# A change to a kernel

A Trainium2 kernel in raw Bass. Each change is traced through the code before it is run; then its result is given, and at the end why.

## The inputs

From the reference program:

~~~python
kernel_name = 'mk_macaron_d1_jaxref_r4_d1dc18'
~~~

The reference program's inputs, by name, type and shape:

~~~text
L0_attn_x: float32 [16, 512, 256]
L0_attn_Wq: float32 [256, 256]
L0_attn_bq: float32 [256]
L0_attn_Wk: float32 [256, 256]
L0_attn_bk: float32 [256]
L0_attn_Wv: float32 [256, 256]
L0_attn_bv: float32 [256]
L0_attn_Wo: float32 [256, 256]
L0_attn_bo: float32 [256]
L0_ffn_sim_matrix: float32 [256, 16]
L0_ffn_gates: float32 [16]
L0_ffn_q_proj: float32 [16, 256, 64]
L0_ffn_k_proj: float32 [16, 256, 64]
L0_ffn_v_proj: float32 [16, 256, 64]
L0_ffn_o_proj: float32 [16, 64, 256]
~~~

## The kernel

This version passes the check below. Parts that the changes do not touch are left out, as marked.

~~~python
from contextlib import ExitStack
import concourse.bass as bass
from concourse import mybir
F32 = mybir.dt.float32
ALU = mybir.AluOpType
ACT = mybir.ActivationFunctionType
ds = bass.ds
P = 128
NB, T, D = 16, 512, 256
KC = D // P
TPB = T // P
TILES = NB * TPB
H, HD = 16, D // 16
HG = 4
GROUPS = H // HG
STEPS = NB * GROUPS
UNITS = HG * TPB
E, ED = 16, 64
QKV = 3 * ED
TOPK = 31
ROUNDS = (TOPK + 7) // 8
LAST = TOPK - 8 * (ROUNDS - 1) - 1
SLOTS = 16
RING = 8
TOP_LAG, EXP_LAG, MASK_LAG, OUT_LAG, PV_LAG, CTX_LAG = 3, 4, 5, 6, 7, 8
RINGE = 4
LAG_B = 5
LAG_A = 5
RINGX = 10
CHUNKS = E // 2
CTXW = HG * (HD + 1)
BIG = 3.0e38
MASKED = -1.0e30
START = {"a": 3, "b": 0}
BANK = {
    "ctxT": (-1, 2), "x": (0, 1), "hT": (2, 2), "lg": (3, 1),
    "ch0": (8, 1), "ch1": (8, 2), "ch2": (9, 1), "ch3": (9, 2), "ch4": (10, 1), "ch5": (10, 2), "ch6": (11, 1),
    "ch7": (11, 2), "qkT": (13, 1), "sc": (13, 2), "pT": (16, 2), "pv": (17, 1), "mixT0": (18, 1),
    "mixT1": (18, 2), "y": (19, 1), "xn": (21, 2),
}
ONLY_A, ONLY_B = ("ctxT", "x"), ("xn",)
def fill(job, key, t, last=False):
    keys = [k for k in BANK if k not in (ONLY_B if job == "a" else ONLY_A)]
    def time(k):
        return 2 * BANK[k][0] + BANK[k][1]
    own = keys.index(key)
    after = 0 if last else sum(time(k) + 2 * SLOTS < time(key) for k in keys)
    still = 0 if isinstance(t, int) and t == 0 else sum(time(k) - 2 * SLOTS > time(key) for k in keys)
    return t * len(keys) + (own + after - still)
def fills(job):
    return TILES * (len(BANK) - len(ONLY_B if job == "a" else ONLY_A))
def build(nc, x, wqk, bqk, wv, bv, wo, bo, sim, gates, wf, wof, out):
    with ExitStack() as ctx:
        def sb(name, *shape):
            return ctx.enter_context(nc.sbuf_tensor(name, list(shape), F32))
        def bank(name):
            return ctx.enter_context(nc.psum_tensor(name, [P, 512], F32))
        def sem(name):
            return ctx.enter_context(nc.semaphore(name))
        ident = sb("ident", P, P)
        ident2 = sb("ident2", P, P)
        ones = sb("ones", P, P)
        minus_half = sb("minus_half", P, E)
        minus_one = sb("minus_one", P, E)
        simg = sb("simg", P, E)
        maskw = sb("maskw", P, (2 * TPB - 1) * P)
        wo_sb = sb("wo_sb", P, KC, D)
        bo_row = sb("bo_row", 1, D)
        wf_sb = sb("wf_sb", P, KC, E * QKV)
        wof_sb = sb("wof_sb", P, E * ED // P, D)
        simn = sb("simn", P, KC, E)
        simsq = sb("simsq", P, KC, E)
        simr = sb("simr", P, E)
        gate_row = sb("gate_row", 1, 4, E)
        sig = sb("sig", P, E)
        wqk_cur = sb("wqk_cur", P, 2 * KC, P)
        bqk_cur = sb("bqk_cur", P, 2)
# ... lines 78 to 81 left out
        QT = sb("QT", P, T)
        KT = sb("KT", P, T)
        VT = sb("VT", HG * HD, T)
        V1 = sb("V1", P, TPB, HG, 2 * HD)
        cT = sb("cT", P, P)
        S = sb("S", P, RING, T)
        W = sb("W", P, 2, T)
        M8 = sb("M8", P, RING, 8 * ROUNDS)
        NM = sb("NM", P, RING, 1)
        MK = sb("MK", P, T)
        EX = sb("EX", P, RINGE, T)
# ... lines 93 to 98 left out
        class Job:
            def __init__(self, n):
# ... lines 101 to 145 left out
                self.mixT = sb(f"mixT_{n}", P, E * ED // P, P)
        jobs = {n: Job(n) for n in "ab"}
        for n, J in jobs.items():
            J.F = bank(f"pF{n}")
            J.sem = {k: sem(f"{k}_{n}") for k in (
                "full", "read",
                "x_in", "x_sum", "x_mean", "x_sq", "x_eps", "x_rstd", "x_bias", "h_norm", "h_sq", "h_guard",
                "h_rinv", "lg", "lg_top", "lg_pair", "lg_repl", "gate", "gate_exp", "gate_em", "gate_sum",
                "gate_rec", "rw", "qkv_add", "qk_ready", "v_ready", "sc_max", "sc_nmax", "sc_exp",
                "sc_rec", "rw_sum", "mix")}
        jobs["a"].sem.update({k: sem(k) for k in ("ctx_rec", "ctx_norm", "out_st")})
        jobs["b"].sem.update({k: sem(k) for k in ("y_mean", "y_sq", "y_eps", "y_rstd", "y_bias", "xn_norm")})
        y = sb("y", P, D)
        smy = sb("smy", P, 1)
# ... lines 160 to 163 left out
        vex = sb("vex", P, 1)
        xn = sb("xn", P, D)
        pS = [bank("pS0"), bank("pS1")]
        pT = [bank("pT0"), bank("pT1")]
        pO = bank("pO")
        pG = bank("pG")
# ... lines 170 to 199 left out
        PASSES = 2 * ROUNDS - 1
        TH = 8 * (ROUNDS - 1) + LAST
        block = ctx.enter_context(nc.Block())
        def wait(eng, s, v):
            if not isinstance(v, int) or v > 0:
                eng.wait_ge(s, v)
        def held(eng, *counts):
            for s, v in counts:
                wait(eng, s, v)
            eng.sem_inc(s_passed[eng.engine], 1)
# ... lines 210 to 230 left out
        def both(a, b, j):
            out = []
            for n, (t, before) in (("a", a), ("b", b)):
                if before is not None:
                    out.append((jobs[n], before, j - START[n] + SLOTS, t is None))
                if t is not None:
                    out.append((jobs[n], t, j - START[n], False))
            return out
        def masked(eng, s, l):
            if l < 0:
                s, l = s - 1, l + UNITS
            if isinstance(s, int) and s < 0:
                return
            if l % HG == HG - 1:
                wait(eng, s_prd, s * TPB + (l // HG + 1))
            else:
                wait(eng, s_pr, s * (UNITS - TPB) + (l // HG * (HG - 1) + l % HG + 1))
        def lagged(s, j, lag, attn, prev):
            if (j >= lag and not attn) or (j < lag and not prev):
                return None
            return s * UNITS + (j - lag)
        x_t = x.rearrange("b (n p) d -> (b n) p d", p=P)
        out_t = out.rearrange("b (n p) d -> (b n) p d", p=P)
        LOADS = 6
        @block.sync
        def _(sp):
            sp.dma_start(simn[:], sim.rearrange("(c p) e -> p c e", p=P)).then_inc(s_ld, 16)
            sp.dma_start(gate_row[:, 0, :], gates).then_inc(s_ld, 16)
            sp.dma_start(jobs["b"].x[:, 0:D], x_t[0]).then_inc(jobs["b"].sem["x_in"], 16)
            sp.dma_start(wf_sb[:], wf).then_inc(s_ld, 16)
            sp.dma_start(wof_sb[:], wof).then_inc(s_ld, 16)
            sp.dma_start(wo_sb[:], wo).then_inc(s_ld, 16)
            sp.dma_start(bo_row[:], bo).then_inc(s_ld, 16)
            def step(sp, s, attn, prev, a, b, nx):
                if nx is not None:
# ... lines 266 to 277 left out
                    last = isinstance(s, int) and s >= STEPS - LAG_B or (
                        s is not None and not isinstance(s, int) and s.min_val >= STEPS - LAG_B)
                    sp.wait_ge(jobs["b"].sem["read"],
                               fills("b") if last else fill("b", "xn", nb * TPB + TPB - 1) + 1)
                    sp.dma_start(xnT[:], xnT_all[:, ds((nb % 2) * KC * T, KC * T)]
                                 .rearrange("p (c t) -> p c t", c=KC)).then_inc(s_xc, 16)
                t, before = b
                if t is not None:
                    J = jobs["b"]
                    if before is not None:
                        sp.wait_ge(J.sem["full"], fill("b", "y", before) + 1)
                    sp.dma_start(J.x[:, ds((t + 1) % 2 * D, D)], x_t[ds((t + 1) % TILES, 1)]
                                 .rearrange("a p d -> (a p) d")).then_inc(J.sem["x_in"], 16)
                t, before = a
                if before is not None:
                    J = jobs["a"]
                    sp.wait_ge(J.sem["read"], fill("a", "y", before, t is None) + 1)
                    sp.dma_start(out_t[ds(before, 1)].rearrange("a p d -> (a p) d"), y[:]
                                 ).then_inc(J.sem["out_st"], 16)
            emit(sp, step)
            sp.wait_ge(jobs["a"].sem["out_st"], 16 * TILES)
            sp.wait_ge(jobs["b"].sem["x_in"], 16 * (TILES + 1))
        @block.tensor
        def _(pe):
            pe.wait_ge(s_ld, 16 * LOADS)
            pe.wait_ge(s_cst, 3)
            pe.wait_ge(s_simsq, 1)
            for c in range(KC):
                mm = nc.tensor.matmul(pG[:, 0:E], ones[:], simsq[:, c, :], start=c == 0, stop=c == KC - 1)
            mm.then_inc(s_simps, 1)
            pe.wait_ge(s_grec, 1)
            nc.tensor.matmul(pO[:, 0:E], ones[0:1, :], gate_row[:, 3, :], start=True, stop=True).then_inc(s_gps, 1)
            pe.wait_ge(s_simr, 1)
            pe.wait_ge(s_sig, 1)
            pe.wait_ge(s_simn, 1)
            pe.wait_ge(s_ini, 4)
            def x_add(F, two, src, t, ring):
                return nc.tensor.matmul(F[:, 0:D], (ident2 if two else ident)[:], src[:, ds((t % ring) * D, D)],
                                        start=False, stop=True)
            def ffn(J, t, r, part, last):
                q = J.sem
                F = J.F
                key = [k for k in BANK if BANK[k] == (r, part) and k not in (ONLY_B if J.n == "a" else ONLY_A)]
                if not key:
                    return
                key = key[0]
                ready = {"ctxT": ("ctx_norm", t + 1), "hT": ("h_norm", t + 1), "qkT": ("qk_ready", t + 1),
                         "pT": ("sc_exp", t + 1), "pv": ("v_ready", t + 1), "mixT0": ("mix", t + 1),
                         "xn": ("xn_norm", t + 1), "x": ("read", None), "y": ("read", None)}.get(key)
                waits = []
                if ready and ready[1] is not None:
                    waits.append((q[ready[0]], ready[1]))
                if key == "x":
                    waits.append((jobs["b"].sem["read"], fill("b", "y", t) + 1))
                waits.append((q["read"], fill(J.n, key, t, last)))
                if key == "qkT":
                    held(pe, *waits)
                else:
                    for w in waits:
                        wait(pe, *w)
                if key == "ctxT":
                    cn = ctxn[:].rearrange("p g h d -> p (g h d)")
                    for c in range(KC):
                        mm = nc.tensor.transpose(F[:, c * P:(c + 1) * P], cn[:, c * P:(c + 1) * P], ident[:])
                if key == "x":
                    for c in range(KC):
                        nc.tensor.matmul(F[:, 0:D], ctxT[:, c, :], wo_sb[:, c, :], start=c == 0, stop=False)
                    nc.tensor.matmul(F[:, 0:D], ones[0:1, :], bo_row[:], start=False, stop=False)
                    mm = x_add(F, False, x1r, t, RINGX)
                if key == "hT":
                    for c in range(KC):
                        mm = nc.tensor.transpose(F[:, c * P:(c + 1) * P], J.h[:, c * P:(c + 1) * P], ident[:])
                if key == "lg":
                    for c in range(KC):
                        mm = nc.tensor.matmul(F[:, 0:E], J.hT[:, c, :], simn[:, c, :], start=c == 0,
                                              stop=c == KC - 1)
                if key[:2] == "ch":
                    w = 2 * QKV
                    at = int(key[2:]) * w
                    for c in range(KC):
                        mm = nc.tensor.matmul(F[:, 0:w], J.hT[:, c, :], wf_sb[:, c, at:at + w],
                                              start=c == 0, stop=c == KC - 1)
                if key == "qkT":
                    for c in range(2):
                        mm = nc.tensor.transpose(F[0:ED, c * P:(c + 1) * P], J.qk[:, c * ED:(c + 1) * ED], ident[:])
                if key == "sc":
                    nc.tensor.matmul(F[:, :], J.qT[0:ED, :], J.kT[0:ED, :], start=True, stop=False)
                    mm = nc.tensor.matmul(F[:, :], ident[:], maskw[:, ds((TPB - 1 - t % TPB) * P, T)],
                                          start=False, stop=True)
                if key == "pT":
                    for c in range(TPB):
                        mm = nc.tensor.transpose(F[:, c * P:(c + 1) * P], J.Pf[:, c * P:(c + 1) * P], ident[:])
                if key == "pv":
                    for c in range(TPB):
                        mm = nc.tensor.matmul(F[:, 0:ED], J.PTf[:, c * P:(c + 1) * P], J.vall[:, c, :],
# ... lines 373 to 378 left out
                if key == "y":
                    for c in range(E * ED // P):
                        nc.tensor.matmul(F[:, 0:D], J.mixT[:, c, :], wof_sb[:, c, :], start=c == 0, stop=False)
                    mm = x_add(F, True, J.x, t, 2)
                if key == "xn":
                    for c in range(KC):
                        mm = nc.tensor.transpose(F[:, c * P:(c + 1) * P], xn[:, c * P:(c + 1) * P], ident[:])
                mm.then_inc(q["full"], 1)
            def step(pe, s, attn, prev, a, b, nx):
                for j in range(SLOTS):
# ... lines 389 to 405 left out
                    if u is not None:
# ... lines 407 to 409 left out
                        for c in range(TPB):
                            mm = nc.tensor.transpose(pT[lj % 2][:, c * P:(c + 1) * P],
                                                     EX[:, lj % RINGE, c * P:(c + 1) * P], ident[:])
                        mm.then_inc(s_pt, 1)
# ... lines 414 to 443 left out
                        pe.wait_ge(s_w, 64 * (nx + 1))
                        pe.wait_ge(s_xc, 16 * (nx + 1))
                        if attn:
                            pe.wait_ge(s_ve, s + 1)
                        for c in range(KC):
                            mm = nc.tensor.matmul(pG[:, :], wqk_cur[:, c, :], xnT[:, c, :], start=c == 0,
                                                  stop=c == KC - 1)
                        mm.then_inc(s_qp, 1)
                    if nx is not None and j == 15:
                        pe.wait_ge(s_qe, nx + 1)
                        for c in range(KC):
                            mm = nc.tensor.matmul(pG[:, :], wqk_cur[:, KC + c, :], xnT[:, c, :], start=c == 0,
                                                  stop=c == KC - 1)
                        mm.then_inc(s_kp, 1)
            emit(pe, step)
        @block.scalar
        def _(act):
            act.wait_ge(s_ld, 16 * LOADS)
            nc.scalar.activation(gate_row[:, 1, :], gate_row[:, 0, :], ACT.Exp, scale=-1.0).then_inc(s_gexp, 1)
            act.wait_ge(s_gps, 1)
            nc.scalar.copy(sig[:], pO[:, 0:E]).then_inc(s_sig, 1)
            def ffn(J, t, r, part, last):
                q = J.sem
                F = J.F
                x_now = J.x[:, ds((t % 2) * D, D)]
                if J.n == "b" and (r, part) == (0, 1):
                    held(act, (q["x_in"], (t + 1) * 16))
                    nc.scalar.activation(J.junk[:], x_now, ACT.Copy, accum_out=J.sm[:]).then_inc(q["x_sum"], 1)
                if (r, part) == (1, 1):
                    held(act, (q["x_mean"], t + 1))
                    nc.scalar.activation(J.junk[:], x_now, ACT.Square, bias=J.mn[:], accum_out=J.vs[:]
                                         ).then_inc(q["x_sq"], 1)
                if (r, part) == (2, 1):
                    held(act, (q["x_bias"], t + 1))
                    nc.scalar.activation(J.h[:], x_now, ACT.Identity, scale=J.rstd[:], bias=J.nmr[:]
                                         ).then_inc(q["h_norm"], 1)
                    act.wait_ge(q["h_norm"], t + 1)
                    nc.scalar.activation(J.junk[:], J.h[:], ACT.Square, accum_out=J.ss[:]).then_inc(q["h_sq"], 1)
                if (r, part) == (6, 1):
                    act.wait_ge(q["gate"], 7 * t + 7)
                    nc.scalar.activation(J.eg[:], J.RL[:], ACT.Exp, bias=J.nv[:]).then_inc(q["gate_exp"], 1)
                if (r, part) == (7, 1):
                    act.wait_ge(q["gate_em"], t + 1)
                    nc.scalar.activation(J.junk[:, 0:E], J.em[:], ACT.Copy, accum_out=J.gs[:]
                                         ).then_inc(q["gate_sum"], 1)
                if (r, part) == (16, 1):
                    act.wait_ge(q["sc_nmax"], t + 1)
                    nc.scalar.activation(J.Pf[:], J.Sr[:], ACT.Exp, bias=J.nm[:], scale=ED ** -0.5,
                                         accum_out=J.rs[:]).then_inc(q["sc_exp"], 1)
                if J.n == "b" and (r, part) == (20, 1):
                    held(act, (q["y_mean"], t + 1))
                    nc.scalar.activation(J.junk[:], x1r[:, ds((t % RINGX) * D, D)], ACT.Square, bias=mny[:],
                                         accum_out=vsy[:]).then_inc(q["y_sq"], 1)
                if J.n == "b" and (r, part) == (21, 1):
                    held(act, (q["y_bias"], t + 1))
                    nc.scalar.activation(xn[:], x1r[:, ds((t % RINGX) * D, D)], ACT.Identity, scale=rstdx[:],
                                         bias=nmrx[:]).then_inc(q["xn_norm"], 1)
                key = [k for k in BANK if BANK[k] == (r, part) and k not in (ONLY_B if J.n == "a" else ONLY_A)]
                if not key:
                    return
                key = key[0]
                waits = [(q["full"], fill(J.n, key, t, last) + 1)]
                if key == "lg":
                    waits.append((q["h_rinv"], t + 1))
                if key == "ch0":
                    waits.append((q["rw"], t + 1))
                if key == "y" and J.n == "a":
                    waits.append((q["out_st"], t * 16))
                if key == "xn" and (not isinstance(t, int) and t.min_val >= LAG_B or isinstance(t, int) and
                                    t >= LAG_B):
                    waits.append((s_xc, (t - LAG_B + 1) * 16))
                held(act, *waits) if key in ("x", "y", "xn") else [wait(act, *w) for w in waits]
                two = F[:, 0:D].rearrange("p (c t) -> p c t", c=KC)
                if key == "ctxT":
                    ins = nc.scalar.copy(ctxT[:], two)
                if key == "x":
                    ins = nc.scalar.activation(x_now, F[:, 0:D], ACT.Copy, accum_out=J.sm[:])
                if key == "hT":
                    ins = nc.scalar.copy(J.hT[:], two)
                if key == "lg":
                    ins = nc.scalar.activation(J.Lr[:], F[:, 0:E], ACT.Copy, scale=J.rinv[:])
                if key[:2] == "ch":
                    for k in range(2):
                        e = 2 * int(key[2:]) + k
                        ins = nc.scalar.activation(J.MX[:, e, :], F[:, k * QKV:(k + 1) * QKV], ACT.Copy,
                                                   scale=J.rw[:, e:e + 1])
                if key == "qkT":
                    nc.scalar.copy(J.qT[0:ED, :], F[0:ED, 0:P])
                    ins = nc.scalar.copy(J.kT[0:ED, ds((t % TPB) * P, P)], F[0:ED, P:2 * P])
                if key == "sc":
                    ins = nc.scalar.copy(J.Sr[:], F[:])
                if key == "pT":
                    ins = nc.scalar.copy(J.PTf[:], F[:])
                if key == "pv":
                    ins = nc.scalar.copy(J.att[:], F[:, 0:ED])
                if key[:4] == "mixT":
                    k = 4 * int(key[4:])
                    ins = nc.scalar.copy(J.mixT[:, k:k + 4, :], F[:].rearrange("p (c t) -> p c t", c=4))
                if key == "y":
                    if J.n == "a":
                        ins = nc.scalar.activation(y[:], F[:, 0:D], ACT.Copy, scale=0.5)
                    else:
                        ins = nc.scalar.activation(x1r[:, ds((t % RINGX) * D, D)], F[:, 0:D], ACT.Copy,
                                                   scale=0.5, accum_out=smy[:])
                if key == "xn":
                    off = ((t // TPB) % 2) * (KC * T) + (t % TPB) * P
                    for c in range(KC):
                        ins = nc.scalar.copy(xnT_all[:, ds(off + c * T, P)], F[:, c * P:(c + 1) * P])
                ins.then_inc(q["read"], 1)
            def step(act, s, attn, prev, a, b, nx):
                for j in range(SLOTS):
# ... lines 555 to 566 left out
                    if lagged(s, j, CTX_LAG, attn, prev) is not None and (j - CTX_LAG) % HG == HG - 1:
                        lq = (j - CTX_LAG) % SLOTS // HG
                        ls = s if j >= CTX_LAG else s - 1
                        if not isinstance(ls, int) and ls.min_val >= LAG_A or isinstance(ls, int) and ls >= LAG_A:
                            act.wait_ge(jobs["a"].sem["ctx_norm"], ls - LAG_A + 1)
                        act.wait_ge(s_ot, ls * TPB + lq + 1)
                        nc.scalar.copy(ctxr[:, ds((ls // GROUPS) % 2, 1), ds(ls % GROUPS, 1),
# ... lines 574 to 579 left out
                    if u is not None:
                        lj = (j - OUT_LAG) % SLOTS
                        act.wait_ge(s_pt, u + 1)
                        wait(act, s_pv, u - 1)
                        nc.scalar.copy(PTs[:, lj % 2, :], pT[lj % 2][:]).then_inc(s_pe, 1)
                    for J, t, r, last in both(a, b, j):
                        ffn(J, t, r, 2, last)
# ... lines 587 to 606 left out
                        nc.scalar.activation(KT[:], pG[:], ACT.Identity, bias=bqk_cur[:, 1:2]).then_inc(s_ke, 1)
            emit(act, step)
        @block.vector
        def _(dve):
            nc.vector.memset(V1[:], 0.0).then_inc(s_ini, 1)
            dve.wait_ge(s_ini, 1)
            nc.vector.memset(V1[:, :, :, HD:HD + 1], 1.0)
            for n in "ab":
                J = jobs[n]
                nc.vector.memset(J.mr8[:], BIG)
                nc.vector.memset(J.kT[:], 0.0)
                ins = nc.vector.memset(J.vall[:], 0.0)
                ins.then_inc(s_ini, 1)
            dve.wait_ge(s_ld, 16 * LOADS)
            nc.vector.tensor_tensor(simsq[:], simn[:], simn[:], ALU.mult).then_inc(s_simsq, 1)
            dve.wait_ge(s_gexp, 1)
            nc.vector.tensor_scalar(gate_row[:, 2, :], gate_row[:, 1, :], 1.0, None, ALU.add).then_inc(s_gadd, 1)
            dve.wait_ge(s_gadd, 1)
            nc.vector.reciprocal(gate_row[:, 3, :], gate_row[:, 2, :]).then_inc(s_grec, 1)
            dve.wait_ge(s_simps, 1)
            nc.vector.tensor_scalar(simg[:], pG[:, 0:E], 1e-24, None, ALU.max).then_inc(s_simg, 1)
            dve.wait_ge(s_simr, 1)
            for c in range(KC):
                ins = nc.vector.tensor_tensor(simn[:, c, :], simn[:, c, :], simr[:], ALU.mult)
            ins.then_inc(s_simn, 1)
            dve.wait_ge(s_ini, 3)
            nc.vector.memset(M8[:], 0.0).then_inc(s_ini, 1)
            dve.wait_ge(s_ini, 4)
            dve.wait_ge(s_cst, 3)
            nc.vector.memset(M8[:], 0.0).then_inc(s_const, 1)
            dve.wait_ge(s_sig, 1)
            def ffn(J, t, r, last):
                q = J.sem
                if J.n == "a" and r == -3:
                    held(dve, (s_o, (t // TPB) * (GROUPS * TPB) + GROUPS * TPB))
                    nc.vector.reciprocal(crec[:], ctxr[:, ds((t // TPB) % 2, 1), :, ds((t % TPB) * CTXW, CTXW)]
                                         .rearrange("p a g (h e) -> p (a g) h e", h=HG)[:, :, :, HD]
                                         ).then_inc(q["ctx_rec"], 1)
                if r == 4:
                    wait(dve, q["read"], fill(J.n, "lg", t) + 1)
                    nc.vector.tensor_tensor(J.L[:], J.Lr[:], sig[:], ALU.subtract).then_inc(q["lg"], 1)
                    held(dve, (q["lg"], t + 1))
                    nc.vector.max(J.v8[:], J.L[:]).then_inc(q["lg_top"], 1)
                    dve.wait_ge(q["lg_top"], t + 1)
                    nc.vector.tensor_copy(J.mr8[:, 0:2], J.v8[:, 0:2]).then_inc(q["lg_pair"], 1)
                    held(dve, (q["lg_pair"], t + 1))
                    nc.vector.match_replace(J.R[:], J.mr8[:], J.L[:], -BIG).then_inc(q["lg_repl"], 1)
                if r == 14:
                    held(dve, (q["read"], fill(J.n, "sc", t) + 1))
                    nc.vector.reduce_max(J.mxr[:], J.Sr[:], axis=mybir.AxisListType.X).then_inc(q["sc_max"], 1)
            def keep(s, j, attn, prev):
                v = lagged(s, j, MASK_LAG + 1, attn, prev)
                l = (j - MASK_LAG - 1) % SLOTS
                if v is None or l % HG != HG - 1:
                    return
                dve.wait_ge(s_ex, v + 1)
                nc.vector.scalar_tensor_tensor(
                    out=EX[:, l % RINGE, :], in0=S[:, l % RING, :], scalar=M8[:, l % RING, TH:TH + 1],
                    in1=EX[:, l % RINGE, :], op0=ALU.is_ge, op1=ALU.mult).then_inc(s_prd, 1)
            def step(dve, s, attn, prev, a, b, nx):
                for j in range(SLOTS):
                    u = lagged(s, j, TOP_LAG, attn, prev)
                    if j % 2 == 1:
                        if u is None and prev and j < MASK_LAG + 1:
                            dve.wait_ge(s_tk, s * UNITS * PASSES)
                        keep(s, j, attn, prev)
                    if u is not None and j % 2 == 1:
                        done = u * PASSES
                        r0 = (j - TOP_LAG) % RING
                        src = [S[:, r0 + i, :] for i in range(2)]
                        for k in range(PASSES):
                            if k == 2:
                                dve.wait_ge(s_tk, done + 2)
                                nc.vector.tensor_scalar(NM[:, r0:r0 + 2, 0], M8[:, r0:r0 + 2, 0], -HD ** -0.5, None,
                                                        ALU.mult).then_inc(s_nm, 1)
                            for i in range(2):
                                m = M8[:, r0 + i, k // 2 * 8:k // 2 * 8 + 8]
                                if k == 0:
                                    held(dve, (s_ev, u + i + 1))
                                else:
                                    held(dve, (s_tk, done + 2 * k + i - 1))
                                if k % 2 == 0:
                                    nc.vector.max(m, src[i]).then_inc(s_tk, 1)
                                else:
                                    to = W[:, i, :]
                                    nc.vector.match_replace(to, m, src[i], -BIG).then_inc(s_tk, 1)
# ... lines 693 to 697 left out
        def _(pool):
            nc.gpsimd.memset(ident[:], 0.0).then_inc(s_cst, 1)
            nc.gpsimd.memset(ones[:], 1.0)
            nc.gpsimd.memset(minus_half[:], -0.5)
            nc.gpsimd.memset(minus_one[:], -1.0)
            nc.gpsimd.memset(maskw[:], 0.0).then_inc(s_cst, 1)
            pool.wait_ge(s_cst, 2)
            nc.gpsimd.affine_select(out=maskw[:], in_=maskw[:], compare_op=ALU.is_ge, fill=MASKED,
                                    base=(TPB - 1) * P, pattern=[[-1, (2 * TPB - 1) * P]], channel_multiplier=1)
            nc.gpsimd.affine_select(out=ident2[:], in_=ident[:], compare_op=ALU.not_equal, fill=2.0, base=0,
                                    pattern=[[-1, P]], channel_multiplier=1)
            nc.gpsimd.affine_select(out=ident[:], in_=ident[:], compare_op=ALU.not_equal, fill=1.0, base=0,
                                    pattern=[[-1, P]], channel_multiplier=1).then_inc(s_cst, 1)
            pool.wait_ge(s_cst, 3)
            pool.wait_ge(s_simg, 1)
            nc.gpsimd.tensor_tensor(simr[:], simg[:], minus_half[:], ALU.pow).then_inc(s_simr, 1)
            def rstd(src, v1, v2, op1, op2, guarded, out, src_ready, guard_ready, out_ready, t):
                held(pool, (src_ready, t + 1))
                ops = (op1,) if op2 is None else (op1, op2)
                nc.gpsimd.tensor_scalar(guarded[:], src[:], v1, v2, *ops).then_inc(guard_ready, 1)
                pool.wait_ge(guard_ready, t + 1)
                nc.gpsimd.tensor_tensor(out[:], guarded[:], minus_half[:, 0:1], ALU.pow).then_inc(out_ready, 1)
            def ffn(J, t, r, last):
                q = J.sem
                if J.n == "a" and r == -2:
                    held(pool, (q["ctx_rec"], t + 1))
                    c = ctxr[:, ds((t // TPB) % 2, 1), :, ds((t % TPB) * CTXW, CTXW)].rearrange(
                        "p a g (h e) -> p (a g) h e", h=HG)
                    nc.gpsimd.tensor_tensor(ctxn[:], c[:, :, :, 0:HD],
                                            crec[:].unsqueeze(3).broadcast_to([P, GROUPS, HG, HD]),
                                            ALU.mult).then_inc(q["ctx_norm"], 1)
                if r == 0:
                    held(pool, (q["x_sum"], t + 1) if J.n == "b" else (q["read"], fill("a", "x", t) + 1))
                    nc.gpsimd.tensor_scalar(J.mn[:], J.sm[:], -1.0 / D, None, ALU.mult).then_inc(q["x_mean"], 1)
                if r == 1:
                    rstd(J.vs, 1.0 / D, 1e-5, ALU.mult, ALU.add, J.ve, J.rstd, q["x_sq"], q["x_eps"],
                         q["x_rstd"], t)
                    held(pool, (q["x_rstd"], t + 1))
                    nc.gpsimd.tensor_scalar(J.nmr[:], J.mn[:], J.rstd[:], None, ALU.mult).then_inc(q["x_bias"], 1)
                if r == 2:
                    rstd(J.ss, 1e-24, None, ALU.max, None, J.ve, J.rinv, q["h_sq"], q["h_guard"], q["h_rinv"], t)
                if r == 5:
                    g = q["gate"]
                    pool.wait_ge(q["lg_repl"], t + 1)
                    nc.gpsimd.tensor_tensor(J.fb[:], J.R[:], J.L[:], ALU.subtract).then_inc(g, 1)
                    nc.gpsimd.tensor_scalar(J.na[:], J.v8[:, 0:1], 0.0, None, ALU.is_le).then_inc(g, 1)
                    nc.gpsimd.tensor_scalar(J.pos[:], J.L[:], 0.0, None, ALU.is_gt).then_inc(g, 1)
                    nc.gpsimd.tensor_scalar(J.RL[:], J.L[:], 0.0, None, ALU.max).then_inc(g, 1)
                    nc.gpsimd.tensor_scalar(J.nv[:], J.v8[:, 0:1], 0.0, -1.0, ALU.max, ALU.mult).then_inc(g, 1)
                    held(pool, (g, 7 * t + 5))
                    nc.gpsimd.tensor_scalar(J.fb2[:], J.fb[:], 0.0, J.na[:], ALU.is_lt, ALU.mult).then_inc(g, 1)
                    pool.wait_ge(g, 7 * t + 6)
                    nc.gpsimd.tensor_tensor(J.mk[:], J.fb2[:], J.pos[:], ALU.add).then_inc(g, 1)
                if r == 6:
                    pool.wait_ge(q["gate"], 7 * t + 7)
                    pool.wait_ge(q["gate_exp"], t + 1)
                    nc.gpsimd.tensor_tensor(J.em[:], J.eg[:], J.mk[:], ALU.mult).then_inc(q["gate_em"], 1)
                if r == 7:
                    pool.wait_ge(q["gate_sum"], t + 1)
                    nc.gpsimd.tensor_tensor(J.rgs[:], J.gs[:], minus_one[:, 0:1], ALU.pow).then_inc(q["gate_rec"], 1)
                    held(pool, (q["gate_rec"], t + 1))
                    nc.gpsimd.tensor_scalar(J.rw[:], J.em[:], J.rgs[:], None, ALU.mult).then_inc(q["rw"], 1)
                if r in (10, 11, 12):
                    k = r - 9
                    pool.wait_ge(q["read"], fill(J.n, f"ch{2 * k + 1}", t) + 1)
                    if k > 1:
                        pool.wait_ge(q["qkv_add"], 4 * t + k - 1)
                    nc.gpsimd.tensor_tensor(J.MX[:, 0:4, :], J.MX[:, 0:4, :], J.MX[:, 4 * k:4 * k + 4, :], ALU.add
                                            ).then_inc(q["qkv_add"], 1)
                if r == 12:
                    pool.wait_ge(q["qkv_add"], 4 * t + 3)
                    nc.gpsimd.tensor_tensor(J.MX[:, 0:2, :], J.MX[:, 0:2, :], J.MX[:, 2:4, :], ALU.add
                                            ).then_inc(q["qkv_add"], 1)
                    pool.wait_ge(q["qkv_add"], 4 * t + 4)
                    nc.gpsimd.tensor_tensor(J.qk[:], J.MX[:, 0, 0:2 * ED], J.MX[:, 1, 0:2 * ED], ALU.add
                                            ).then_inc(q["qk_ready"], 1)
                    nc.gpsimd.tensor_tensor(J.vall[:, ds(t % TPB, 1), :].rearrange("p a d -> p (a d)"),
                                            J.MX[:, 0, 2 * ED:QKV], J.MX[:, 1, 2 * ED:QKV], ALU.add
                                            ).then_inc(q["v_ready"], 1)
                if r == 15:
                    held(pool, (q["sc_max"], t + 1))
                    nc.gpsimd.tensor_scalar(J.nm[:], J.mxr[:], -ED ** -0.5, None, ALU.mult).then_inc(q["sc_nmax"], 1)
                if r == 16:
                    pool.wait_ge(q["sc_exp"], t + 1)
                    nc.gpsimd.tensor_tensor(J.rrs[:], J.rs[:], minus_one[:, 0:1], ALU.pow).then_inc(q["sc_rec"], 1)
                    held(pool, (q["sc_rec"], t + 1))
                    nc.gpsimd.tensor_scalar(J.rwn[:], J.rw[:], J.rrs[:], None, ALU.mult).then_inc(q["rw_sum"], 1)
                if r == 17:
                    pool.wait_ge(q["read"], fill(J.n, "pv", t, last) + 1)
                    pool.wait_ge(q["rw_sum"], t + 1)
                    nc.gpsimd.tensor_tensor(J.mix[:], J.att[:].unsqueeze(1).broadcast_to([P, E, ED]),
                                            J.rwn[:].unsqueeze(2).broadcast_to([P, E, ED]), ALU.mult
                                            ).then_inc(q["mix"], 1)
                if J.n == "b" and r == 19:
                    held(pool, (q["read"], fill("b", "y", t, last) + 1))
                    nc.gpsimd.tensor_scalar(mny[:], smy[:], -1.0 / D, None, ALU.mult).then_inc(q["y_mean"], 1)
                if J.n == "b" and r == 20:
                    rstd(vsy, 1.0 / D, 1e-5, ALU.mult, ALU.add, vex, rstdx, q["y_sq"], q["y_eps"], q["y_rstd"], t)
                    held(pool, (q["y_rstd"], t + 1))
                    nc.gpsimd.tensor_scalar(nmrx[:], mny[:], rstdx[:], None, ALU.mult).then_inc(q["y_bias"], 1)
            def step(pool, s, attn, prev, a, b, nx):
                for j in range(SLOTS):
                    u = lagged(s, j, MASK_LAG, attn, prev)
                    lj = (j - MASK_LAG) % SLOTS
                    if u is not None and lj % HG < HG - 1:
                        n = (s if j >= MASK_LAG else s - 1) * (UNITS - TPB) + (lj // HG * (HG - 1) + lj % HG)
                        held(pool, (s_pr, n), (s_tk, u * PASSES + (2 * PASSES - 1 if lj % 2 == 0 else PASSES)))
                        nc.gpsimd.tensor_scalar(MK[:], S[:, lj % RING, :], M8[:, lj % RING, TH:TH + 1], None,
                                                ALU.is_ge).then_inc(s_ge, 1)
                        pool.wait_ge(s_ge, n + 1)
                        pool.wait_ge(s_ex, u + 1)
                        nc.gpsimd.tensor_tensor(EX[:, lj % RINGE, :], MK[:], EX[:, lj % RINGE, :], ALU.mult
                                                ).then_inc(s_pr, 1)
                    for J, t, r, last in both(a, b, j):
                        ffn(J, t, r, last)
            emit(pool, step)
def kernel(**inputs):
    import numpy as np
    import concourse.bacc as bacc
    from concourse.bass_utils import run_bass_kernel_spmd as run
    v = {k.replace("L0_", ""): np.ascontiguousarray(a) for k, a in inputs.items()}
    def heads(w):
        w = w.reshape(GROUPS, HG, HD, -1)
        w = np.concatenate([w, np.zeros_like(w)], axis=2)
        return w.reshape(GROUPS, P, -1)
    def by_chunk(w):
        return w.reshape(-1, P, w.shape[-1]).transpose(1, 0, 2)
    wq, wk = (heads(v[n]).transpose(0, 2, 1).reshape(GROUPS, KC, P, P) for n in ("attn_Wq", "attn_Wk"))
    arrays = {
        "x": v["attn_x"],
        "wqk": np.concatenate([wq, wk], axis=1).transpose(0, 2, 1, 3),
        "bqk": np.concatenate([heads(v["attn_bq"]), heads(v["attn_bk"])], axis=2),
        "wv": v["attn_Wv"].T.reshape(KC, P, GROUPS, HG * HD).transpose(2, 1, 0, 3),
        "bv": v["attn_bv"].reshape(GROUPS, HG * HD, 1),
        "wo": by_chunk(v["attn_Wo"].T),
# ... lines 833 to 841 left out
    args = [nc.dram_tensor(f"in_{k}", a.shape, mybir.dt.from_np(a.dtype), kind="ExternalInput").ap()
            for k, a in arrays.items()]
    out = nc.dram_tensor("out_y", (NB, T, D), F32, kind="ExternalOutput").ap()
# ... lines 845 to 848 left out
~~~

## The check

Each version is built for the chip and then run in the instruction-level simulator with its race detector on. The run must end, and the outputs must be finite and agree with the reference within bounds. A version can fail by a data race, a semaphore race, a deadlock, NaN or inf, wrong values, a read of memory that it has not written, or a refusal by the build. The simulator fills memory that was never written with NaN and refuses most reads of bytes that still belong to an earlier tile.

## Change 1, to the kernel above

~~~diff
--- before.py
+++ after.py
@@ -31,12 +31,12 @@
 CTXW = HG * (HD + 1)
 BIG = 3.0e38
 MASKED = -1.0e30
-START = {"a": 3, "b": 0}
+START = {"a": 4, "b": 0}
 BANK = {
     "ctxT": (-1, 2), "x": (0, 1), "hT": (2, 2), "lg": (3, 1),
-    "ch0": (8, 1), "ch1": (8, 2), "ch2": (9, 1), "ch3": (9, 2), "ch4": (10, 1), "ch5": (10, 2), "ch6": (11, 1),
-    "ch7": (11, 2), "qkT": (13, 1), "sc": (13, 2), "pT": (16, 2), "pv": (17, 1), "mixT0": (18, 1),
-    "mixT1": (18, 2), "y": (19, 1), "xn": (21, 2),
+    "ch0": (9, 1), "ch1": (9, 2), "ch2": (10, 1), "ch3": (10, 2), "ch4": (11, 1), "ch5": (11, 2), "ch6": (12, 1),
+    "ch7": (12, 2), "qkT": (14, 1), "sc": (14, 2), "pT": (18, 2), "pv": (19, 1), "mixT0": (20, 1),
+    "mixT1": (20, 2), "y": (21, 1), "xn": (23, 2),
 }
 ONLY_A, ONLY_B = ("ctxT", "x"), ("xn",)
 def fill(job, key, t, last=False):
@@ -479,22 +479,22 @@
                                          ).then_inc(q["h_norm"], 1)
                     act.wait_ge(q["h_norm"], t + 1)
                     nc.scalar.activation(J.junk[:], J.h[:], ACT.Square, accum_out=J.ss[:]).then_inc(q["h_sq"], 1)
-                if (r, part) == (6, 1):
+                if (r, part) == (7, 1):
                     act.wait_ge(q["gate"], 7 * t + 7)
                     nc.scalar.activation(J.eg[:], J.RL[:], ACT.Exp, bias=J.nv[:]).then_inc(q["gate_exp"], 1)
-                if (r, part) == (7, 1):
+                if (r, part) == (8, 1):
                     act.wait_ge(q["gate_em"], t + 1)
                     nc.scalar.activation(J.junk[:, 0:E], J.em[:], ACT.Copy, accum_out=J.gs[:]
                                          ).then_inc(q["gate_sum"], 1)
-                if (r, part) == (16, 1):
+                if (r, part) == (18, 1):
                     act.wait_ge(q["sc_nmax"], t + 1)
                     nc.scalar.activation(J.Pf[:], J.Sr[:], ACT.Exp, bias=J.nm[:], scale=ED ** -0.5,
                                          accum_out=J.rs[:]).then_inc(q["sc_exp"], 1)
-                if J.n == "b" and (r, part) == (20, 1):
+                if J.n == "b" and (r, part) == (22, 1):
                     held(act, (q["y_mean"], t + 1))
                     nc.scalar.activation(J.junk[:], x1r[:, ds((t % RINGX) * D, D)], ACT.Square, bias=mny[:],
                                          accum_out=vsy[:]).then_inc(q["y_sq"], 1)
-                if J.n == "b" and (r, part) == (21, 1):
+                if J.n == "b" and (r, part) == (23, 1):
                     held(act, (q["y_bias"], t + 1))
                     nc.scalar.activation(xn[:], x1r[:, ds((t % RINGX) * D, D)], ACT.Identity, scale=rstdx[:],
                                          bias=nmrx[:]).then_inc(q["xn_norm"], 1)
@@ -642,7 +642,7 @@
                     nc.vector.reciprocal(crec[:], ctxr[:, ds((t // TPB) % 2, 1), :, ds((t % TPB) * CTXW, CTXW)]
                                          .rearrange("p a g (h e) -> p (a g) h e", h=HG)[:, :, :, HD]
                                          ).then_inc(q["ctx_rec"], 1)
-                if r == 4:
+                if r == 5:
                     wait(dve, q["read"], fill(J.n, "lg", t) + 1)
                     nc.vector.tensor_tensor(J.L[:], J.Lr[:], sig[:], ALU.subtract).then_inc(q["lg"], 1)
                     held(dve, (q["lg"], t + 1))
@@ -651,7 +651,7 @@
                     nc.vector.tensor_copy(J.mr8[:, 0:2], J.v8[:, 0:2]).then_inc(q["lg_pair"], 1)
                     held(dve, (q["lg_pair"], t + 1))
                     nc.vector.match_replace(J.R[:], J.mr8[:], J.L[:], -BIG).then_inc(q["lg_repl"], 1)
-                if r == 14:
+                if r == 17:
                     held(dve, (q["read"], fill(J.n, "sc", t) + 1))
                     nc.vector.reduce_max(J.mxr[:], J.Sr[:], axis=mybir.AxisListType.X).then_inc(q["sc_max"], 1)
             def keep(s, j, attn, prev):
@@ -736,7 +736,7 @@
                     nc.gpsimd.tensor_scalar(J.nmr[:], J.mn[:], J.rstd[:], None, ALU.mult).then_inc(q["x_bias"], 1)
                 if r == 2:
                     rstd(J.ss, 1e-24, None, ALU.max, None, J.ve, J.rinv, q["h_sq"], q["h_guard"], q["h_rinv"], t)
-                if r == 5:
+                if r == 6:
                     g = q["gate"]
                     pool.wait_ge(q["lg_repl"], t + 1)
                     nc.gpsimd.tensor_tensor(J.fb[:], J.R[:], J.L[:], ALU.subtract).then_inc(g, 1)
@@ -748,23 +748,23 @@
                     nc.gpsimd.tensor_scalar(J.fb2[:], J.fb[:], 0.0, J.na[:], ALU.is_lt, ALU.mult).then_inc(g, 1)
                     pool.wait_ge(g, 7 * t + 6)
                     nc.gpsimd.tensor_tensor(J.mk[:], J.fb2[:], J.pos[:], ALU.add).then_inc(g, 1)
-                if r == 6:
+                if r == 7:
                     pool.wait_ge(q["gate"], 7 * t + 7)
                     pool.wait_ge(q["gate_exp"], t + 1)
                     nc.gpsimd.tensor_tensor(J.em[:], J.eg[:], J.mk[:], ALU.mult).then_inc(q["gate_em"], 1)
-                if r == 7:
+                if r == 8:
                     pool.wait_ge(q["gate_sum"], t + 1)
                     nc.gpsimd.tensor_tensor(J.rgs[:], J.gs[:], minus_one[:, 0:1], ALU.pow).then_inc(q["gate_rec"], 1)
                     held(pool, (q["gate_rec"], t + 1))
                     nc.gpsimd.tensor_scalar(J.rw[:], J.em[:], J.rgs[:], None, ALU.mult).then_inc(q["rw"], 1)
-                if r in (10, 11, 12):
-                    k = r - 9
+                if r in (11, 12, 13):
+                    k = r - 10
                     pool.wait_ge(q["read"], fill(J.n, f"ch{2 * k + 1}", t) + 1)
                     if k > 1:
                         pool.wait_ge(q["qkv_add"], 4 * t + k - 1)
                     nc.gpsimd.tensor_tensor(J.MX[:, 0:4, :], J.MX[:, 0:4, :], J.MX[:, 4 * k:4 * k + 4, :], ALU.add
                                             ).then_inc(q["qkv_add"], 1)
-                if r == 12:
+                if r == 13:
                     pool.wait_ge(q["qkv_add"], 4 * t + 3)
                     nc.gpsimd.tensor_tensor(J.MX[:, 0:2, :], J.MX[:, 0:2, :], J.MX[:, 2:4, :], ALU.add
                                             ).then_inc(q["qkv_add"], 1)
@@ -774,24 +774,24 @@
                     nc.gpsimd.tensor_tensor(J.vall[:, ds(t % TPB, 1), :].rearrange("p a d -> p (a d)"),
                                             J.MX[:, 0, 2 * ED:QKV], J.MX[:, 1, 2 * ED:QKV], ALU.add
                                             ).then_inc(q["v_ready"], 1)
-                if r == 15:
+                if r == 17:
                     held(pool, (q["sc_max"], t + 1))
                     nc.gpsimd.tensor_scalar(J.nm[:], J.mxr[:], -ED ** -0.5, None, ALU.mult).then_inc(q["sc_nmax"], 1)
-                if r == 16:
+                if r == 18:
                     pool.wait_ge(q["sc_exp"], t + 1)
                     nc.gpsimd.tensor_tensor(J.rrs[:], J.rs[:], minus_one[:, 0:1], ALU.pow).then_inc(q["sc_rec"], 1)
                     held(pool, (q["sc_rec"], t + 1))
                     nc.gpsimd.tensor_scalar(J.rwn[:], J.rw[:], J.rrs[:], None, ALU.mult).then_inc(q["rw_sum"], 1)
-                if r == 17:
+                if r == 19:
                     pool.wait_ge(q["read"], fill(J.n, "pv", t, last) + 1)
                     pool.wait_ge(q["rw_sum"], t + 1)
                     nc.gpsimd.tensor_tensor(J.mix[:], J.att[:].unsqueeze(1).broadcast_to([P, E, ED]),
                                             J.rwn[:].unsqueeze(2).broadcast_to([P, E, ED]), ALU.mult
                                             ).then_inc(q["mix"], 1)
-                if J.n == "b" and r == 19:
+                if J.n == "b" and r == 21:
                     held(pool, (q["read"], fill("b", "y", t, last) + 1))
                     nc.gpsimd.tensor_scalar(mny[:], smy[:], -1.0 / D, None, ALU.mult).then_inc(q["y_mean"], 1)
-                if J.n == "b" and r == 20:
+                if J.n == "b" and r == 22:
                     rstd(vsy, 1.0 / D, 1e-5, ALU.mult, ALU.add, vex, rstdx, q["y_sq"], q["y_eps"], q["y_rstd"], t)
                     held(pool, (q["y_rstd"], t + 1))
                     nc.gpsimd.tensor_scalar(nmrx[:], mny[:], rstdx[:], None, ALU.mult).then_inc(q["y_bias"], 1)
~~~

### Trace

1. Hunks in diff order.
 - Constants: `START["a"]` goes 3 to 4. In `BANK`, ch0..ch7 move one round later, qkT/sc go 13 to 14, pT 16 to 18, pv 17 to 19, mixT 18 to 20, y 19 to 21, xn 21 to 23. These feed `fill`, so every wait on `full` and `read`, and the banks `pFa`/`pFb`.
 - ScalarE: gate exp 6 to 7, gate sum 7 to 8, score exp 16 to 18, y square 20 to 22, xn 21 to 23.
 - VectorE: router top-k block 4 to 5, `reduce_max` 14 to 17.
 - GpSimd: gate 5 to 6, em 6 to 7, rw 7 to 8, MX adds 10-12 to 11-13 with `k = r - 10`, nm 15 to 17, rwn 16 to 18, mix 17 to 19, y mean 19 to 21, y rstd 20 to 22.

2. Rounds against slots. `both` gives `j - START[n]` to the current tile and that plus 16 to the one before. For a the current tile runs r = -4..11 and the previous one 12..27; for b they are 0..15 and 16..31. Every round from -3 to 23 is met once per tile. ctxT (-1) lands at j=3, x at j=4, a's y at 21+4-16 = 9, b's y at j=5, b's xn at j=7. No stage is lost.

3. MX adds. `k = r - 10` gives 1, 2, 3 for r = 11, 12, 13, waiting for ch3, ch5, ch7, which sit at (10,2), (11,2), (12,2). The final adds at r=13 wait 4t+3 and 4t+4, and qkT follows at 14 behind `qk_ready`. The indices match the earlier scheme shifted by one.

4. Softmax chain. sc is evacuated at (14,2); VectorE and GpSimd both act at r=17. GpSimd waits `sc_max` t+1, VectorE waits only on `read` for sc, so the shared round makes no cycle between them. ScalarE's exp at (18,1) waits `sc_nmax`; pT at (18,2) waits `sc_exp`. Could `Sr` be overwritten first? The next sc is at 14+16 = 30, after the exp at 18. `rw` is rewritten at 24, after rwn at 18; `vall` at 29, after pv at 19; `MX` at 25, after 13. These close.

5. Ordering of fills in one F bank, with time = 2r+part. New times: ctxT 0, x 1, hT 6, lg 7, ch0..ch7 19..26, qkT 29, sc 30, pT 38, pv 39, mixT0 41, mixT1 42, y 43, xn 48. The next tile adds 32: hT 38, lg 39. These tie with pT and pv. Is a tie numbered correctly? `both` lists the previous tile first, and `after` and `still` compare strictly, so the previous tile's key counts as earlier. Numbering and issue order agree. Old ties (mixT1 with hT at 38, y with lg at 39) worked by the same rule.

6. Lengths. `BANK` has 20 keys; b drops ctxT and x, leaving 18, with y at index 16 and xn at 17. `fills("b")` = 64*18 = 1152. The `read` semaphore of b rises only by `ins.then_inc(q["read"], 1)`, once per key and tile in the ScalarE `ffn`, so its end value is 1152.

7. xn load. SP waits `fills("b") if last else fill("b", "xn", ...) + 1`. For tile 63 the last form is 1152, reached. For an inner tile, xn has after = 2 (hT, lg), and the next tile supplies those fills. ScalarE's xn at j=7 precedes the use of `xnT` in PE's late slots. No cycle shows.

8. Ring of x1r. Given LAG_B = LAG_A = 5, b's tile t runs about ten steps before a's tile t (`emit` is left out). b's y for tile t+10 falls at step t+6, j=5; a's x reads tile t at step t+5, j=4. The read is earlier in PE order, and the ScalarE overwrite waits on a later PE `full`; the Trainium skill states that matmuls complete in program order. Safe.

9. Waits on b's y fill. Three places compute it. SP uses `fill("b", "y", before) + 1` on `full` only when `t is not None`, so before is at most 62. GpSimd at r=21 passes `last`. PE for key x uses `waits.append((jobs["b"].sem["read"], fill("b", "y", t) + 1))`, with no `last`. Is the missing flag harmless?
 - Old times: y 39. `after` counts b keys with time+32 < 39: hT (38) yes, lg (39) no, so 1. For t = 63: 63*18 + 16 + 1 + 1 = 1152. Equal to the total, so it was met once xn had also been read.
 - New times: y 43. hT 38 < 43 and lg 39 < 43, so after = 2. For t = 0, `still` is 0 and the target is 16+2+1 = 19, reachable since tile 1 supplies hT and lg. For t = 30: 540+19 = 559, reachable. For t = 62: 1116+19 = 1135, reachable. For t = 63: 1134 + 16 + 2 + 1 = 1153.
 - `still` for y needs time-32 > 43, that is above 75: none, so nothing is subtracted.

10. Can b's `read` reach 1153? That needs the hT and lg fills of a tile 64. `fills("b")` counts TILES = 64, and SP itself uses 1152 as the end value. The last b tile has only its own remaining fills; its numbering with `last=True` gives y = 63*18+16+1 = 1151 and xn = 1152. No further increment is printed. PE therefore stops at a's x for tile 63.

11. Consequence. PE's stop keeps a's `full` from advancing; ScalarE waits for x of tile 63, GpSimd waits `read` for x, and SP waits for the y of the last a tile and then `out_st` 16*64. None of them feeds b's `read`.

12. Remaining a-side counts. a's y has after = 4 (ctxT, x, hT, lg); SP passes `t is None` as `last`, PE and ScalarE receive `last` from `both`. VectorE's sc at time 30 and lg, and GpSimd's ch keys at most 26, have after = 0, so their omitted flag changes nothing. Only PE's x wait overshoots.

13. Weighing. The unprinted `emit` holds the step order; the printed code gives one evacuation of b per key and tile, and SP itself uses 1152 as the end value. The wait for 1153 against a maximum of 1152 is certain on every schedule, at the last a tile. No earlier race or illegal operand was found, and no operand shape changed. The forecast is a hang near the end of the run.

Verdict before the run: it deadlocks (chance of passing: 4 in 100).

### Result

The version deadlocked.

~~~text
DeadlockException: Deadlock detected!
simulate(): machine quiescent with 6 timeline(s) still parked — deadlock:
  The program has branches, so an instruction said to be still to come may never run.
  Core 0: PE is stuck at I-3444 (RegisterAlu, just before kernel.py:344): read_b (Sem133) is 1152 and must be >= 1153. Everything found on this core that adds to it has run; ACT I-5662 (TensorCopy, kernel.py:551) is the last in program order.
  Core 0: DVE is stuck at I-9788 (TensorTensor, kernel.py:647): read_a (Sem101) is 1193 and must be >= 1198. ACT I-6373 (Activation, kernel.py:528) adds 1 on each pass of its loop, and ACT is stuck in that loop at I-6405; 27 more instructions would add to it.
  Core 0: PL is stuck at I-11789 (EventSemaphore, just before kernel.py:731): read_a (Sem101) is 1193 and must be >= 1194. ACT I-6373 (Activation, kernel.py:528) adds 1 on each pass of its loop, and ACT is stuck in that loop at I-6405; 27 more instructions would add to it.
  Core 0: SP is stuck at I-11920 (FusedRegOps, just before kernel.py:295): read_a (Sem101) is 1193 and must be >= 1201. ACT I-6373 (Activation, kernel.py:528) adds 1 on each pass of its loop, and ACT is stuck in that loop at I-6405; 27 more instructions would add to it.
  Core 0: ACT is stuck at I-6405 (EventSemaphore, just before kernel.py:520): full_a (Sem100) is 1193 and must be >= 1194. PE I-3398 (Matmult, kernel.py:358) adds 1 on each pass of its loop, and PE is stuck in that loop at I-3444; 27 more instructions would add to it.
~~~

## Trying a fix

Steps 9 to 12 of the trace already found it: the omitted `last` in PE's wait for key `"x"` gives 1153 for tile 63, and `read_b` ends at 1152. ACT at 1193 of 1194 in `full_a`, PL, SP and DVE are behind that stop. A repair needs a reachable count covering b's y of the same tile; `xn_norm` gives one.

~~~diff
--- before.py
+++ after.py
@@ -329,5 +329,5 @@
                     waits.append((q[ready[0]], ready[1]))
                 if key == "x":
-                    waits.append((jobs["b"].sem["read"], fill("b", "y", t) + 1))
+                    waits.append((jobs["b"].sem["xn_norm"], t + 1))
                 waits.append((q["read"], fill(J.n, key, t, last)))
                 if key == "qkT":
~~~

`xn_norm` rises once per b tile, on ScalarE, behind `y_bias`, whose chain goes back to the read of b's y that writes `x1r`. It ends at 64, which tile 63 needs. PE already waits for the same count before its own xn transposes, so no cycle or new semaphore race should arise. b's other counts reached their last tile. A fault hidden in the final, never executed step is the main remaining risk. Chance of passing: 88 in 100.

The patched version passed the check.

The pass confirms that `read_b` was the only fault the check found; the patched version was not run on a chip. The patch cures it: `xn_norm` t + 1 follows b's `y` evacuation into `x1r` and is reachable at 64. It asks for a stage later than `y`, but PE waits for the same count before b's xn transposes. Where those come first in PE's order, the new wait is already met; that step order rests on the left-out `emit`. No other place needs mending.

## Why change 1 failed

The deciding rule is that a wait's target may not exceed the increments its semaphore ever gets. It comes from the arithmetic of `fill`, and `fill` without `last` also counts fills of a next tile. Before the change the strict `<` on the tie 39 against 39 left `lg` out, so the last tile's target was exactly the total. A chip would likely hang too: the Trainium skill's page Debugging Trainium Hangs names unsatisfiable semaphore waits as a usual cause.

The trace in hindsight. The forecast of a deadlock was right. Steps 9 and 10 decided it.

Step 11 is false in "SP waits for the y of the last a tile": SP's 1201 is tile 62, 62*19 + 18 + 4 + 1; the last tile's, with `last`, would be 63*19 + 18 + 1 = 1216. "None of them feeds b's `read`" is also false: ScalarE does, through `ins.then_inc(q["read"], 1)`, but the message says everything that adds to it has run.

Two slips change nothing in the verdict. Step 9's "Three places compute it" leaves out the general `fill(J.n, key, t, last)` lines of PE and ScalarE, which pass `last`. Step 10's "needs the hT and lg fills of a tile 64" asks one too many: a single evacuation beyond 1152 would make 1153.

Step 8 leaned on the left-out `emit`; the patched version ran to the end with no race reported. The failing run settles the doubt that `emit` might add increments.

To carry over. When a change moves a stage in a computed fill order, recompute every wait that omits the `last` flag for the final tile, and compare its target with the total number of increments.
